# A change to a kernel

A Trainium2 kernel in raw Bass. Each change is traced through the code before it is run; then its result is given, and at the end why.

## The inputs

From the reference program:

~~~python
kernel_name = 'mk_conv_attn_hybrid_d2_conv_nhwc256_r2_b9772a'
~~~

The reference program's inputs, by name, type and shape:

~~~text
x: float32 [8, 32, 32, 128]
L0_conv_dw1: float32 [128]
L0_conv_pw1: float32 [128, 128]
L0_conv_b1: float32 [128]
L0_conv_dw2: float32 [128]
L0_conv_pw2: float32 [128, 128]
L0_conv_b2: float32 [128]
L0_conv_gamma: float32 [1]
L1_attn_W_in: float32 [584, 128]
L1_attn_conv_w: float32 [320, 4]
L1_attn_conv_b: float32 [320]
L1_attn_dt_bias: float32 [8]
L1_attn_A_log: float32 [8]
L1_attn_Dp: float32 [8]
L1_attn_gnorm_w: float32 [256]
L1_attn_norm_w: float32 [128]
L1_attn_W_out: float32 [128, 256]
L1_ffn_router_w: float32 [8, 128]
L1_ffn_w1: float32 [8, 341, 128]
L1_ffn_w2: float32 [8, 128, 341]
L1_ffn_w3: float32 [8, 341, 128]
~~~

## The kernel

This version passes the check below. Parts that the changes do not touch are left out, as marked.

~~~python
import concourse.bass as bass
from concourse import mybir
from contextlib import ExitStack
def conv_attn_ssm_moe(nc, x, xT, dw1, pw1, b1, dw2, pw2, b2, gamma, w_zdt, w_xbc, conv_w, conv_b,
                      dt_bias, a_log, d_skip, gnorm_w, norm_w, w_outT, routerT, w1T, w3T, w2T, out):
    fp32, bf16, f32r = mybir.dt.float32, mybir.dt.bfloat16, mybir.dt.float32r
    ALU, ACT, AX = mybir.AluOpType, mybir.ActivationFunctionType, mybir.AxisListType
    P = 128
    TILES = x.shape[0] // P
    NT = 8
    SEQ = NT * P
    C = x.shape[1]
    H, HD, NS = 8, 32, 32
    DI = H * HD
    TAPS = 4
    LAG = 6
    ATANH = [1.0, 0.33333157962211934, 0.20012429465084794, 0.1398064909942622, 0.14087686162896493]
    E, TOP = 8, 2
    HID = w1T.shape[2]
    HC = [(P * k, min(P, HID - P * k)) for k in range(-(-HID // P))]
    TOKENS = TILES * P
    REGION = TOKENS + P
    SLOTS = TOP * TILES + E
    ROW = C + 2
    GROUP = 4
    DIGITS = GROUP + 2
    PAD = TOP * TOKENS
    LN_EPS, RMS_EPS, FLT_EPS = 1e-5, 1e-5, 1.1920928955078125e-07
    ctx = ExitStack()
    with ctx:
        def sb(name, shape, dt=fp32):
            return ctx.enter_context(nc.sbuf_tensor(name, shape, dt))
        def ps(name, shape, dt=fp32):
            return ctx.enter_context(nc.psum_tensor(name, shape, dt))
        def sem(name):
            return ctx.enter_context(nc.semaphore(name))
# ... lines 37 to 40 left out
        trib, onesb = sb("trib", [P, P], bf16), sb("onesb", [P, P], bf16)
        HP = P // 2
# ... lines 43 to 54 left out
        XT, X = sb("XT", [P, SEQ]), sb("X", [P, NT, C])
        QH, QL = sb("QH", [P, 2, SEQ], f32r), sb("QL", [P, 2, SEQ], f32r)
        V = sb("V", [P, NT, C])
        PR, PT = sb("PR", [P, SEQ]), sb("PT", [P, SEQ])
        NM, RS, RG = sb("NM", [P, NT]), sb("RS", [P, NT]), sb("RG", [P, NT])
        TA = sb("TA", [P, NT, C])
        BN = sb("BN", [P, NT, 6])
        MV = sb("MV", [P, NT, 2])
        st = sb("st", [P, 2, 7, 4])
        XN = sb("XN", [P, 2, C])
        TR = sb("TR", [P, NT, C])
        XNT = sb("XNT", [P, 2 * P])
        XBC = sb("XBC", [P, 3, TAPS - 1 + SEQ])
        CV, TH = sb("CV", [P, 3, 2 * P]), sb("TH", [P, 3, 2 * P])
        SX = sb("SX", [P, 2, 3, 2 * P])
        CTP = sb("CTP", [P, 2, 2 * P])
        TZ = sb("TZ", [P, 2, DI])
        SZ = sb("SZ", [P, 3, 2, DI])
        dts = sb("dts", [P, 10, 2, H])
        DT = sb("DT", [P, 2, 2, H])
        CT = sb("CT", [P, 2, 2, H])
        ECUM, ETOT, DEC = (sb(n, [P, 2, 2, H]) for n in ("ECUM", "ETOT", "DEC"))
# ... lines 77 to 80 left out
        XDT = sb("XDT", [P, 2, DI + HD])
        XW, YO, Y2 = (sb(n, [P, DI]) for n in ("XW", "YO", "Y2"))
        YG = sb("YG", [P, DI])
        BNAT, GT = sb("BNAT", [P, P]), sb("GT", [P, P])
        ED, M = sb("ED", [P, H, P]), sb("M", [P, H, P])
        ST, STE = sb("ST", [P, DI]), sb("STE", [P, DI])
        SQ, SS = sb("SQ", [P, DI]), sb("SS", [P, 1])
        RY = sb("RY", [P, 2, 2])
        YT = sb("YT", [P, 2, P])
# ... lines 90 to 92 left out
        NMN = sb("NMN", [P, 2, NT])
        XA = sb("XA", [P, TOP, NT, ROW])
        rT = sb("rT", [P, E])
        XR, LR = (sb(n, [P, NT, E]) for n in ("XR", "LR"))
        RB = sb("RB", [P, E])
        LG, PB, SA = (sb(n, [P, NT, E]) for n in ("LG", "PB", "SA"))
        OHS = sb("OHS", [P, NT, E], bf16)
        PM = sb("PM", [P, TOP, NT, E])
        OH = sb("OH", [P, TOP, NT, E])
        M8 = sb("M8", [P, NT, 8])
        IX = sb("IX", [P, NT, 8], mybir.dt.uint32)
        IXF = sb("IXF", [P, NT, TOP])
        r8 = sb("r8", [P, 6, NT])
        OFF = sb("OFF", [P, E])
        iota8, ebase = sb("iota8", [P, E]), sb("ebase", [P, E])
        TOK = sb("TOK", [P, NT])
        SLF = sb("SLF", [P, TOP, NT])
        SL = sb("SL", [P, TOP, NT], mybir.dt.uint32)
        ZT = XA[:].rearrange("p a t c -> p (a t) c")
        ZI = sb("ZI", [P, E], mybir.dt.uint32)
        pidx = sb("pidx", [P, 1])
        NTE, CTE = sb("NTE", [P, E]), sb("CTE", [P, E])
        NTI = sb("NTI", [P, E], mybir.dt.int32)
        itile = sb("itile", [P, SLOTS])
        GE = SX[:].rearrange("p a m t -> p (a m t)")[:, 0:SLOTS * E].rearrange("p (t e) -> p t e", e=E)
        TB = sb("TB", [P, 3, SLOTS])
        EXPERT = sb("EXPERT", [P, SLOTS + DIGITS])
        DIGS = sb("DIGS", [P, SLOTS + 1])
        TBI = sb("TBI", [P, 2, SLOTS + 1], mybir.dt.int32)
        W1, W3 = sb("W1", [P, E * HID]), sb("W3", [P, E * HID])
        W2 = sb("W2", [P, E, len(HC), C])
        GX = sb("GX", [P, GROUP, ROW])
        GXT = TA[:, 0:2, :]
        SH = XT[:, 0:2 * HID].rearrange("p (a h) -> p a h", a=2)
        HH = X[:].rearrange("p t c -> p (t c)")[:, 0:2 * HID].rearrange("p (a h) -> p a h", a=2)
        HT = V[:].rearrange("p t c -> p (t c)")[:, 0:2 * len(HC) * P].rearrange("p (a k t) -> p a k t", a=2, t=P)
        YE = sb("YE", [P, GROUP, C])
        DIX = sb("DIX", [P, GROUP, 1], mybir.dt.uint32)
        GATE = sb("GATE", [P, GROUP, 1])
        xg = nc.dram_tensor("rows_by_expert", [E * REGION + E * P, ROW], fp32, kind="Internal").ap()
        zt = nc.dram_tensor("padding_rows", [E * P, ROW], fp32, kind="Internal").ap()
        yg = nc.dram_tensor("results_by_choice", [PAD + 2 * E * P, C], fp32, kind="Internal").ap()
        pX, pY = ps("pX", [P, 2 * 512]), ps("pY", [P, 2 * 512])
        pa, pb, pc, pd = (ps(n, [P, 512]) for n in ("pa", "pb", "pc", "pd"))
        S = {}
# ... lines 138 to 141 left out
        def s(name):
            if name not in S:
                S[name] = sem(name)
            return S[name]
        def upto(eng, name, base, c):
            if not isinstance(base, int):
                eng.wait_ge(s(name), base + c)
            elif base + c > 0:
                eng.wait_ge(s(name), min(base + c, TILES))
        def apart(eng):
            eng.sem_inc(s("apart"), 1)
        class Steps:
            def __init__(self, eng, name, base, c, tiles, per_tile):
                self.eng, self.sem, self.n = eng, s(name), 0
                self.start, self.total = base * per_tile + c * per_tile, tiles * per_tile
            def did(self, ins, last=False):
                self.n += 1
                assert self.n < self.total
                if last:
                    ins.then_inc(self.sem, self.total - self.n + 1)
                    self.n = self.total
                else:
                    ins.then_inc(self.sem, 1)
            def settle(self):
                self.eng.wait_ge(self.sem, self.start + self.n)
            def then(self, ins, last=False):
                self.did(ins, last)
                self.settle()
        def there(base, c):
            return not isinstance(base, int) or 0 <= base + c < TILES
        block = ctx.enter_context(nc.Block())
        def batches(eng, step):
            for i in range(TILES + 2 * NT - 1):
                step(i // NT * NT, i % NT)
        NLOAD = 1 + 4 + 2 + 3 + 3 + 2 + 1 + 1
        @block.sync
        def _(sp):
            def load(dst, src):
                sp.dma_start(dst, src).then_inc(s("loaded"), 16)
# ... lines 181 to 204 left out
            def load_expert(dst, src):
                sp.dma_start(dst, src).then_inc(s("experts_loaded"), 16)
# ... lines 207 to 213 left out
            def load_xT(n):
                sp.wait_ge(s("v_ps"), n * NT)
                sp.dma_start(XT[:], xT[n * P:n * P + P, :]).then_inc(s("xT_loaded"), 16)
# ... lines 217 to 231 left out
            def fetch(t, j):
                row = sp.value_load(TBI[0:1, 0, bass.ds(t + j, 1)], min_val=0, max_val=E * REGION + (E - 1) * P)
                if not (isinstance(t, int) and t == 0):
                    sp.wait_ge(s("gxt_ps"), t + j + 1 - GROUP)
                    sp.wait_ge(s("dix_ready"), t + j + 1 - GROUP)
                sp.dma_start(GX[:, j, :], xg[bass.ds(row, P), :]).then_inc(s(f"gx{j}_loaded"), 16)
# ... lines 238 to 244 left out
            def y_load(b):
                for c_ in range(TOP):
                    src = yg[bass.ds(b * NT * P + c_ * TOKENS, NT * P), :].rearrange("(t p) c -> p t c", p=P)
                    sp.dma_start(Y01[b % len(Y01)][c_], src).then_inc(s(f"y{b % len(Y01)}_loaded"), 16)
# ... lines 249 to 253 left out
        def _(pe):
            mm = nc.tensor.matmul
            def project_q(halves):
                for h in halves:
                    mm(pX[:, 512 * h:512 * h + 512], pw1s[:], XT[:, 512 * h:512 * h + 512], start=True, stop=True).then_inc(s("q_ps"), NT // 2)
            def project_v():
                for j in range(NT):
                    last = mm(pX[:, P * j:P * j + P], XT[:, P * j:P * j + P], pw2s[:], start=True, stop=True)
                last.then_inc(s("v_ps"), NT)
            def step(base, i):
# ... lines 264 to 292 left out
                if front_b:
# ... lines 294 to 298 left out
                    if base == 0 and i == 4:
                        pe.wait_ge(s("woR_ready"), 1)
                    mm(pd[:, 0:DI + H + E], XNT[:, P:2 * P], wz[:], start=True, stop=True).then_inc(s("z_ps"), 1)
                if there(base, e):
                    upto(pe, "m_ready", base, e + 1)
                    upto(pe, "xdt_ready", base, e + 1)
                    if front_b:
                        upto(pe, "xbc01_evac", base, fb + 2)
                    if decays:
                        upto(pe, "cum1", base, d + 2)
                    if i == 3 and there(base, -2 * NT):
                        upto(pe, "places_read", base, -NT)
                    for h in range(H):
                        mm(pc[:, 64 * h:64 * h + 64], M[:, h, :], XDT[:, e % 2, HD * h:HD * h + 64], start=h == 0, stop=False, skip_group_check=True)
                    y_heads = pc[:].rearrange("p (h w) -> p h w", h=H)
# ... lines 314 to 316 left out
                if there(base, k):
                    upto(pe, "bc_ready", base, k + 1)
                    upto(pe, "t_ready", base, o)
                    for m in range(3):
                        last = nc.tensor.transpose(pa[:, P * m:P * m + P], SX[:, par, m, tk], ident[:])
                    mm(pa[:, 3 * P:4 * P], SX[:, par, 2, tk], CTP[:, par, tk], start=True, stop=True, skip_group_check=True).then_inc(s("xs_ready"), 1)
                if there(base, k):
                    upto(pe, "ct3_ready", base, k + 1)
# ... lines 325 to 346 left out
                if front_a:
# ... lines 348 to 351 left out
                    for j in range(2):
                        last = nc.tensor.transpose(pc[:, P * j:P * j + P], XN[:, j, :], ident[:])
                    last.then_inc(s("xnT_ps"), 2)
                if there(base, o):
                    upto(pe, "pt_act", base, o + 1)
# ... lines 357 to 359 left out
                    for j in range(NT):
                        last = mm(pa[:, 0:C], PT[:, P * j:P * j + P], V[:, j, :], start=j == 0, stop=j == NT - 1)
                    last.then_inc(s("o_ps"), 1)
                if there(base, e):
                    upto(pe, "yT_ready", base, e + 1)
                    for m in range(2):
                        last = mm(pb[:, 0:C + E], YT[:, m, :], wo[:, m, :], start=m == 0, stop=m == 1)
                    last.then_inc(s("out_ps"), 1)
                if decays:
                    upto(pe, "c3_ready", base, d + 2)
# ... lines 370 to 372 left out
                if base == 0 and i == 3:
# ... lines 374 to 377 left out
                    for m in range(2):
                        mm(pd[:, 256 + E * m:256 + E * m + E], SQ[:, P * m:P * m + P], rT[:], start=True, stop=True, skip_group_check=True)
                    mm(pd[:, 256 + 2 * E:256 + 3 * E], ones[:], rT[:], start=True, stop=True, skip_group_check=True).then_inc(s("woR_ps"), 1)
                if i == 2 and there(base, -2 * NT):
                    upto(pe, "onehot_ready", base, -NT)
                    upto(pe, "y2_ready", base, e + 1)
                    mm(pc[:, P:P + NT * E], trib[:], OHS[:].rearrange("p a b -> p (a b)"), start=True, stop=False, skip_group_check=True)
                    for j in range(NT):
                        later = pc[:, P + E * j + E:P + E * NT + E].rearrange("p (a b) -> p a b", b=E)
                        last = mm(later, onesb[:], OHS[:, j:j + 1, :].broadcast_to([P, NT - j, E]), start=False, stop=True, skip_group_check=True)
                    last.then_inc(s("places_ps"), NT)
                if i == 0 and there(base, 0):
                    upto(pe, "exp_ready", base, 1)
                    project_v()
# ... lines 392 to 431 left out
            def x_T(t, j):
                j, t = j % GROUP, t + j // GROUP * GROUP
                pe.wait_ge(s(f"gx{j}_loaded"), t * 4 + 16)
                nc.tensor.transpose(pa[:, 0:P], GX[:, j, 0:C], ident[:]).then_inc(s("gxt_ps"), 1)
            def experts_of(t):
                packed = pe.value_load(TBI[0:1, 1, bass.ds(t, 1)], min_val=0, max_val=E ** DIGITS - 1)
                return [packed // E ** j % E for j in range(DIGITS)]
            def hidden(n, par, expert, between):
                pe.wait_ge(s("gxt_ready"), n)
                cols = bass.ds(expert * HID, HID)
                mm(pX[:, 512 * par:512 * par + HID], GXT[:, par, :], W1[:, cols], start=True, stop=True).then_inc(s("h1_ps"), 1)
                between()
                mm(pY[:, 512 * par:512 * par + HID], GXT[:, par, :], W3[:, cols], start=True, stop=True).then_inc(s("h3_ps"), 1)
            def hidden_T(n, par):
                pe.wait_ge(s("hh_ready"), n)
                if not (isinstance(n, int) and n == 1):
                    pe.wait_ge(s("hT_ready"), n - 1)
                for k, (h0, hn) in enumerate(HC):
                    last = nc.tensor.transpose(pc[0:hn, P * k:P * k + P], HH[:, par, h0:h0 + hn], ident[:])
                last.then_inc(s("hT_ps"), 1)
            def result(n, par, expert):
                pe.wait_ge(s("hT_ready"), n)
                if not isinstance(n, int) or n > 2:
                    pe.wait_ge(s("ye_ready"), n - 2)
                for k, (h0, hn) in enumerate(HC):
                    last = mm((pd, pb)[par][:, 0:C], HT[0:hn, par, k, :], W2[0:hn, bass.ds(expert, 1), k, :], start=k == 0, stop=k == len(HC) - 1)
                last.then_inc(s("y_ps"), 1)
            def group(t):
                experts = experts_of(t)
                for j in range(GROUP):
                    def between():
                        if not (isinstance(t, int) and t + j == SLOTS - 1):
                            x_T(t, j + 1)
                        if not (isinstance(t, int) and t + j == 0):
                            hidden_T(t + j, (j - 1) % 2)
                    hidden(t + j + 1, j % 2, experts[2 + j], between)
                    if not (isinstance(t, int) and t + j < 2):
                        result(t + j - 1, j % 2, experts[j])
# ... lines 470 to 479 left out
        def _(act):
            A = nc.scalar.activation
# ... lines 482 to 484 left out
            def take_q(base, halves):
                for h in halves:
                    q = slice(512 * h, 512 * h + 512)
                    act.wait_ge(s("q_ps"), base + NT // 2 + NT // 2 * h)
                    A(QH[:, base // NT % 2, q], pX[:, q], ACT.Identity, bias=pcol[:, 2:3]).then_inc(s("qh_ready"), NT // 2)
            def step(base, i):
# ... lines 491 to 500 left out
                    upto(act, "conv_ready", base, k + 2)
                    upto(act, "sx_ready", base, k)
                    A(TH[:], CV[:], ACT.Tanh).then_inc(s("th_ready"), 2)
                if front_a:
                    upto(act, "norm_ready", base, fa + 2)
                    upto(act, "xnT_ps", base, fa)
                    for j in range(2):
                        last = A(XN[:, j, :], TA[:, fa % NT + j, :], ACT.Identity, bias=st[:, (fa // 2) % 2, 5, 2 + j:3 + j], scale=st[:, (fa // 2) % 2, 4, 2 + j:3 + j])
                    last.then_inc(s("xn_ready"), 2)
                if front_b:
                    for j in range(2):
                        upto(act, "z_ps", base, fb + j + 1)
                        upto(act, "sz_ready", base, fb)
                        A(TZ[:, j, :], (pb, pd)[j][:, 0:DI], ACT.Tanh).then_inc(s("tz_ready"), 1)
                if decays:
                    upto(act, "cum1", base, d + 2)
                    A(ECUM[:, dpar], CT[:, 0], ACT.Exp)
                    A(ETOT[:, dpar], CT[:, 1], ACT.Exp).then_inc(s("ecum_ready"), 2)
                if there(base, i):
                    upto(act, "nm_ready", base, i + 1)
                    upto(act, "pT_ps", base, i)
                    upto(act, "rg_ready", base, i - 1)
                    A(PR[:], pX[:], ACT.Exp, bias=NM[:, i:i + 1], accum_out=RS[:, i:i + 1]).then_inc(s("exp_ready"), 1)
                if i % 2 == 0 and there(base, k):
                    upto(act, "sx_ready", base, k + 2)
# ... lines 526 to 529 left out
                    A(BNAT[:], pa[:, 2 * P:3 * P], ACT.Copy).then_inc(s("bnat_ready"), 1)
                    upto(act, "m_ready", base, k)
                    A(GT[:], pa[:, 3 * P:4 * P], ACT.Copy).then_inc(s("gT_ready"), 1)
                if front_b:
                    upto(act, "nau_ready", base, fb + 2)
                    A(dts[:, 2], dts[:, 1], ACT.Exp).then_inc(s("enau_ready"), 2)
                if there(base, e):
                    upto(act, "yg_ready", base, e + 1)
                    upto(act, "sst_ready", base, e)
                    A(SQ[:], YG[:], ACT.Square, accum_out=SS[:]).then_inc(s("ss_ready"), 1)
                if there(base, k):
                    upto(act, "d_ps", base, k + 1)
                    A(ED[:].rearrange("p h t -> p (h t)"), pY[:], ACT.Exp).then_inc(s("expD_ready"), 1)
                if i == 7 and there(base, -NT):
                    upto(act, "lsub_ready", base, 0)
                    A(PB[:], LG[:], ACT.Exp).then_inc(s("pexp_ready"), NT)
                if there(base, e):
                    upto(act, "yT_ps", base, e + 1)
                    A(YT[:].rearrange("p a b -> p (a b)"), pb[:, 0:DI], ACT.Copy).then_inc(s("yT_ready"), 1)
                if front_a:
                    upto(act, "xnT_ps", base, fa + 2)
                    A(XNT[:], pc[:, 0:2 * P], ACT.Copy).then_inc(s("xnT_ready"), 2)
                if decays:
                    upto(act, "ct3_ps", base, d + 2)
                    A(CT3[0:48, dpar, :], pd[:, :].bitcast(bf16)[0:48, 0:P], ACT.Copy)
                    A(NCT3[0:48, dpar], pd[:, :].bitcast(bf16)[0:48, None, 0:P].broadcast_to([48, 2, P]), ACT.Copy, scale=-1.0).then_inc(s("ct3_ready"), 2)
                    upto(act, "dec_in", base, d + 2)
                    A(DEC[:, dpar], R1b[:], ACT.Exp).then_inc(s("dec_exp"), 2)
# ... lines 558 to 573 left out
                if front_a:
                    fo = (fa % NT) * P + TAPS - 1
                    upto(act, "xbc2_ps", base, fa + 2)
                    A(XBC[:, 2, fo:fo + 256], pY[:, 0:256], ACT.Copy).then_inc(s("xbc2_evac"), 2)
                    upto(act, "xbc01_ps", base, fa + 2)
                    A(XBC[:, 0:2, fo:fo + 256], pc[:].rearrange("p (m t) -> p m t", m=2), ACT.Copy).then_inc(s("xbc01_evac"), 2)
                if i == 7 and there(base, -NT):
                    upto(act, "rstd2_ready", base, 0)
                    if base == NT:
                        act.wait_ge(s("zt_saved"), 32)
# ... lines 584 to 595 left out
            def normed(base, grp):
                for j in range(4 * grp, 4 * grp + 4):
                    last = A(XA[:, 0, j, 0:C], T2[:, base - 2 * NT + j, :], ACT.Identity, bias=rs2[:, 2, j:j + 1], scale=rs2[:, 1, j:j + 1])
                last.then_inc(s("xa_ready"), 4)
# ... lines 600 to 604 left out
            def rows_T(n, par):
                act.wait_ge(s("gxt_ps"), n)
                A(GXT[:, par, :], pa[:, 0:P], ACT.Copy).then_inc(s("gxt_ready"), 1)
            def silu(n, par):
                act.wait_ge(s("h1_ps"), n)
                A(SH[:, par, :], pX[:, 512 * par:512 * par + HID], ACT.Silu).then_inc(s("silu_ready"), 1)
            def gate(t, j):
                n = t + j + 1
                act.wait_ge(s("y_ps"), n)
                act.wait_ge(s("dix_ready"), n)
                if not (isinstance(t, int) and t == 0):
                    act.wait_ge(s(f"ye{j}_scattered"), t * 4)
                A(YE[:, j, :], (pd, pb)[j % 2][:, 0:C], ACT.Copy, scale=GATE[:, j, 0:1]).then_inc(s("ye_ready"), 1)
            def group(t):
                for j in range(GROUP):
                    if not (isinstance(t, int) and t + j == SLOTS - 1):
                        rows_T(t + j + 2, (j + 1) % 2)
                    silu(t + j + 1, j % 2)
                    if j >= 2:
                        gate(t, j - 2)
                    elif not (isinstance(t, int) and t == 0):
                        gate(t - GROUP, GROUP + j - 2)
# ... lines 627 to 640 left out
        def _(pool):
# ... lines 642 to 689 left out
            SPREAD = {(3, 3): (0, 1), (4, 2): (2, 3), (5, 2): (4, 5, 6, 7), (7, 2): (8, 9, 10), (0, 2): (11, 12), (1, 2): (13, 14, 15)}
            norming = {}
            def norm_for_experts(base, a, b):
                upto(pool, "mv2_ready", base, b - NT)
                if a == 0:
                    norming[base] = Steps(pool, "norm2_steps", base, -NT, NT, 2)
                steps, n = norming[base], b - a
                mean1, mean2, var2 = NMN[:, (base // NT + 1) % 2, a:b], MV2[:, a:b, 0], MV2[:, a:b, 1]
                r = lambda k: rs2[:, k, a:b]
                apart(pool)
                g.tensor_tensor(r(3), mean1, mean2, ALU.add)
                steps.then(g.tensor_scalar(r(0), var2, LN_EPS, 1.0, ALU.add, ALU.mult))
                steps.then(g.tensor_tensor(r(1), r(0), mhalf[:, 0:1].broadcast_to([P, n]), ALU.pow))
                g.tensor_tensor(r(0), mean2, r(1), ALU.mult)
                steps.then(g.tensor_tensor(r(3), r(3), r(1), ALU.mult), b == NT)
                apart(pool)
                g.tensor_scalar(r(3), r(3), -1.0, 1.0, ALU.mult, ALU.mult)
                last = g.tensor_scalar(r(2), r(0), -1.0, 1.0, ALU.mult, ALU.mult)
                if b == NT:
                    last.then_inc(s("rstd2_ready"), NT)
            def step(base, i):
# ... lines 711 to 714 left out
                def scatters(place):
                    if there(base, -2 * NT if i > 2 else -3 * NT) and not (last_scatter and i > 2):
                        for j in SPREAD.get((i, place), ()):
                            scatter_rows(j)
# ... lines 719 to 737 left out
                    upto(pool, "state_ps", base, k)
                    g.tensor_tensor(v3(XW), v3(XDT[:, k % 2, :]), b3(DEC), ALU.mult).then_inc(s("xw_ready"), 1)
                scatters(1)
                if there(base, e):
                    upto(pool, "ss_ready", base, e + 1)
                    upto(pool, "t2_ready", base, e)
                    apart(pool)
# ... lines 745 to 759 left out
                if i % 2 == 0 and there(base, fn):
# ... lines 761 to 771 left out
                    g.tensor_tensor(st[:, (fn // 2) % 2, 6, 2:4], st[:, (fn // 2) % 2, 0, 2:4], st[:, (fn // 2) % 2, 4, 2:4], ALU.mult)
                    g.tensor_tensor(st[:, (fn // 2) % 2, 5, 0:4].rearrange("p (a b) -> p a b", a=2), st[:, (fn // 2) % 2, 4, 0:4].rearrange("p (a b) -> p a b", a=2),
                                    NMN[:, (base + fn) // NT % 2, None, fn % NT:fn % NT + 2].broadcast_to([P, 2, 2]), ALU.mult).then_inc(s("norm_ready"), 2)
                if i == 6 and there(base, -NT):
                    norm_for_experts(base, NT - 1, NT)
                if i == 7 and there(base, NT):
                    bias_x(base + NT, 0)
                if i == 3 and there(base, 0) and base > 0:
                    bias_x(base, 1)
            def bias_x(base, h):
                pool.wait_ge(s(f"x{h}_loaded"), 2 * base + 16)
                g.tensor_tensor(X[:, 4 * h:4 * h + 4, :], X[:, 4 * h:4 * h + 4, :], b2b[:, None, :].broadcast_to([P, 4, C]), ALU.add).then_inc(s("x_biased"), 4)
            def scatter_rows(j):
                g.indirect_dma_start(xg, bass.IndirectOffsetOnAxis(ap=SL[:, j // NT, j % NT:j % NT + 1], axis=0), XA[:, j // NT, j % NT, :], None).then_inc(s(f"scattered{j // NT}"), 16)
# ... lines 786 to 790 left out
            def put(t, j):
                pool.wait_ge(s("ye_ready"), t + j + 1)
                apart(pool)
                g.indirect_dma_start(yg, bass.IndirectOffsetOnAxis(ap=DIX[:, j, :], axis=0), YE[:, j, :], None).then_inc(s(f"ye{j}_scattered"), 16)
# ... lines 795 to 798 left out
        def _(dve):
            v = nc.vector
            tt, ts, stt = v.tensor_tensor, v.tensor_scalar, v.scalar_tensor_tensor
            def take_ql(base, halves):
                for h in halves:
                    q = slice(512 * h, 512 * h + 512)
                    dve.wait_ge(s("qh_ready"), base + NT // 2 + NT // 2 * h)
                    stt(QL[:, base // NT % 2, q], pX[:, q], pcol[:, 2:3], QH[:, base // NT % 2, q].bitcast(fp32), ALU.add, ALU.subtract).then_inc(s("q_ready"), NT // 2)
            bc = lambda a: a[:, :, None].broadcast_to([P, NT, E])
            routing = {}
            def logits(base):
                routing[base - NT] = Steps(dve, "route_steps", base, -NT, NT, 4)
                upto(dve, "rstd2_ready", base, 0)
                tt(LG[:], LR[:], bc(rs2[:, 1, :]), ALU.mult)
                routing[base - NT].did(tt(SA[:], bc(rs2[:, 3, :]), RB[:, None, :].broadcast_to([P, NT, E]), ALU.mult))
            def centred(b):
                routing[b].settle()
                routing[b].did(tt(LG[:], LG[:], SA[:], ALU.add))
            def logits_max(b):
                routing[b].settle()
                routing[b].did(v.tensor_reduce(r8[:, 0, :], LG[:], AX.X, ALU.max))
            def below(b):
                routing[b].settle()
                tt(LG[:], LG[:], bc(r8[:, 0, :]), ALU.subtract).then_inc(s("lsub_ready"), NT)
            def sums(b):
                upto(dve, "pexp_ready", b, NT)
                routing[b].did(v.tensor_reduce(r8[:, 1, :], PB[:], AX.X, ALU.add))
            def inverse_sums(b):
                routing[b].settle()
                routing[b].did(v.reciprocal(r8[:, 2, :], r8[:, 1, :]))
            def shares(b):
                routing[b].settle()
                routing[b].did(tt(PB[:], PB[:], bc(r8[:, 2, :]), ALU.mult))
            def best(b, js):
                routing[b].settle()
                apart(dve)
                for j in js:
                    last = v.max(M8[:, j, :], PB[:, j, :])
                routing[b].did(last)
            def best_index(b, js):
                routing[b].settle()
                apart(dve)
                for j in js:
                    last = v.max_index(IX[:, j, :], M8[:, j, :], PB[:, j, :])
                routing[b].did(last)
            def one_hots(b):
                steps = routing[b]
                steps.settle()
                steps.then(v.tensor_copy(IXF[:], IX[:, :, 0:TOP]))
                for c_ in range(TOP):
                    last = tt(OH[:, c_], iota8[:, None, :].broadcast_to([P, NT, E]), bc(IXF[:, :, c_]), ALU.is_equal)
                steps.then(last)
                tt(OHS[:], OH[:, 0], OH[:, 1], ALU.add).then_inc(s("onehot_ready"), NT)
            def both_best(b):
                if b > 0:
                    dve.wait_ge(s("scattered1"), b * 16)
                v.tensor_copy(XA[:, 0, :, C + 1], TOK[:])
                ts(XA[:, 1, :, C + 1], TOK[:], float(TOKENS), None, ALU.add)
                routing[b].did(tt(r8[:, 3, :], M8[:, :, 0], M8[:, :, 1], ALU.add))
            def not_zero(b):
                routing[b].settle()
                routing[b].did(ts(r8[:, 4, :], r8[:, 3, :], 1e-9, None, ALU.add))
                ts(TOK[:], TOK[:], float(NT * P), None, ALU.add)
            def inverse(b):
                routing[b].settle()
                routing[b].did(v.reciprocal(r8[:, 5, :], r8[:, 4, :]))
            def gates(b):
                routing[b].settle()
                for c_ in range(TOP):
                    last = tt(XA[:, c_, :, C], M8[:, :, c_], r8[:, 5, :], ALU.mult)
                last.then_inc(s("xb_ready"), NT)
            def places(b):
                upto(dve, "places_ps", b, NT)
                routing[b].then(tt(SA[:], pc[:, P:P + NT * E].rearrange("p (a b) -> p a b", b=E), OFF[:, None, :].broadcast_to([P, NT, E]), ALU.add))
                tt(OFF[:], pc[:, P + NT * E:P + NT * E + E], OFF[:], ALU.add).then_inc(s("places_read"), NT)
            def rows(b):
                routing[b].then(tt(PM[:], OH[:], SA[:, None, :, :].broadcast_to([P, TOP, NT, E]), ALU.mult))
                routing[b].then(v.tensor_reduce(SLF[:], PM[:], AX.X, ALU.add), True)
                v.tensor_copy(SL[:], SLF[:]).then_inc(s("slots_ready"), NT)
            def step(base, i):
# ... lines 879 to 887 left out
                CUM, TOT = CT[:, 0], CT[:, 1]
                def conv(tap, m):
                    fo = (d % NT) * P
                    return stt(CV[:, m, :], XBC[:, m, fo + tap:fo + tap + 256], cw[:, m, tap:tap + 1], CV[:, m, :], ALU.mult, ALU.add)
                if decays:
                    upto(dve, "cum_ps", base, d + 2)
                    upto(dve, "dec_exp", base, d)
                    tt(CT[:].rearrange("p m a h -> p (m a) h"), pc[:, 0:4 * H].rearrange("p (n h) -> p n h", h=H),
                       hrow[:, 1:2, :].broadcast_to([P, 4, H]), ALU.mult).then_inc(s("cum1"), 2)
                    upto(dve, "cv_evac", base, d + 2)
                    for m in range(3):
                        last = conv(2, m)
                    last.then_inc(s("conv_tap2"), 2)
                if i == 2 and routes:
                    one_hots(b)
                if i == 3 and routes:
                    places(b)
                if there(base, i):
                    upto(dve, "s_ready", base, i + 1)
                    upto(dve, "exp_ready", base, i - NT + 1)
                    v.tensor_reduce(NM[:, i:i + 1], pX[:], AX.X, ALU.max, negate=True).then_inc(s("nm_ready"), 1)
                if i == 3 and routes:
                    rows(b)
                if i % 2 == 0 and there(base, k):
                    upto(dve, "th_ready", base, k + 2)
                    stt(SX[:, par].rearrange("p a b -> p (a b)"), TH[:].rearrange("p a b -> p (a b)"), 1.0, CV[:].rearrange("p a b -> p (a b)"), ALU.add, ALU.mult).then_inc(s("sx_ready"), 2)
# ... lines 914 to 920 left out
                if there(base, e):
# ... lines 922 to 927 left out
                    else:
                        last = v.tensor_copy(v3(Y2), y_heads)
                    last.then_inc(s("y2_ready"), 1)
                if front_b:
                    upto(dve, "u_ready", base, fb + 2)
                    stt(dts[:, 1], dts[:, 0], -1.0, dts[:, 0], ALU.mult, ALU.min).then_inc(s("nau_ready"), 2)
                    ts(dts[:, 3], dts[:, 0], 0.0, None, ALU.max)
                    steps = Steps(dve, "softplus_steps", base, fb, 2, 8)
                if there(base, k):
                    upto(dve, "gT_ready", base, k + 1)
                    upto(dve, "xw_ready", base, k - 1)
                    upto(dve, "ydiag_ps", base, k - 1)
# ... lines 940 to 989 left out
                    upto(dve, "ct3_ps", base, d)
                    v.tensor_copy(C3[:, 0], CUM).then_inc(s("cum2"), 2)
                    tt(R1b[:], TOT, CUM, ALU.subtract).then_inc(s("dec_in"), 2)
                if i == 7 and there(base, -NT):
                    logits(base)
                if decays:
                    upto(dve, "cum2", base, d + 2)
                    tt(R1[:], CUM, C3[:, 0], ALU.subtract).then_inc(s("cum3"), 2)
                if i == 7 and there(base, -NT):
                    centred(base - NT)
                if i == 1 and routes:
                    best_index(b, range(3))
                if decays:
                    upto(dve, "cum3", base, d + 2)
                    v.tensor_copy(C3[:, 1], R1[:]).then_inc(s("cum4"), 2)
                if i == 7 and there(base, -NT):
                    logits_max(base - NT)
                if i == 1 and routes:
                    best_index(b, range(3, 6))
                if decays:
                    upto(dve, "cum4", base, d + 2)
                    tt(C3[:, 2], R1[:], C3[:, 1], ALU.subtract).then_inc(s("c3_ready"), 2)
                if i == 7 and there(base, -NT):
                    below(base - NT)
                if i == 1 and routes:
                    best_index(b, range(6, NT))
                if there(base, k):
                    upto(dve, "expD_ready", base, k + 1)
                    upto(dve, "gT_ready", base, k + 1)
                    upto(dve, "ydiag_ps", base, k)
                    tt(M[:], ED[:], GT[:, None, :].broadcast_to([P, H, P]), ALU.mult).then_inc(s("m_ready"), 1)
                if decays:
                    upto(dve, "conv_tap2", base, d + 2)
                    for m in range(3):
                        last = conv(1, m)
                    last.then_inc(s("conv_tap1"), 2)
                if there(base, o):
                    upto(dve, "rg_ready", base, o + 1)
                    upto(dve, "o_ps", base, o + 1)
                    if o % 4 == 0:
                        upto(dve, "x_biased", base, o + 4)
                    stt(TA[:, o % NT, :], pa[:, 0:C], RG[:, o % NT:o % NT + 1], X[:, o % NT, :], ALU.mult, ALU.add).then_inc(s("t_ready"), 1)
                if there(base, e):
                    upto(dve, "out_ps", base, e + 1)
                    upto(dve, "ry_ready", base, e + 1)
                    upto(dve, "tr_ready", base, e + 1)
                    stt(LR[:, e % NT, :], pb[:, C:C + E], RY[:, 1, 0:1], XR[:, e % NT, :], ALU.mult, ALU.add)
                    t2 = T2[:, base + e, :]
                    stt(t2, pb[:, 0:C], RY[:, 1, 0:1], TR[:, e % NT, :], ALU.mult, ALU.add).then_inc(s("t2_ready"), 1)
                if i in (4, 6) and there(base, NT):
                    take_ql(base + NT, [i // 6])
                if there(base, o):
                    upto(dve, "t_ready", base, o + 1)
                    v.bn_stats(BN[:, o % NT, :], TA[:, o % NT, :]).then_inc(s("bn_ready"), 1)
                if there(base, e):
                    upto(dve, "t2_ready", base, e + 1)
                    apart(dve)
                    v.bn_stats(BN2[:, e % NT, :], t2).then_inc(s("bn2_ready"), 1)
                if decays:
                    upto(dve, "conv_tap1", base, d + 2)
                    for m in range(3):
                        last = conv(0, m)
# ... lines 1052 to 1059 left out
                    dve.wait_ge(s("woR_ps"), 1)
                    v.tensor_copy(wo[:, :, C:], pd[:, 256:256 + 2 * E].rearrange("p (m e) -> p m e", m=2))
                    v.tensor_copy(RB[:], pd[:, 256 + 2 * E:256 + 3 * E]).then_inc(s("woR_ready"), 1)
                if there(base, k) and k % NT != 0:
                    upto(dve, "state_ps", base, k + 1)
                    upto(dve, "y2_ready", base, k)
                    tt(v3(YO), v3(pd), b3(ECUM), ALU.mult).then_inc(s("yo_ready"), 1)
                if there(base, e):
                    if e % NT == 0:
# ... lines 1069 to 1131 left out
            def gated(n, par):
                dve.wait_ge(s("silu_ready"), n)
                dve.wait_ge(s("h3_ps"), n)
                tt(HH[:, par, :], SH[:, par, :], pY[:, 512 * par:512 * par + HID], ALU.mult).then_inc(s("hh_ready"), 1)
            def turned(n, par):
                dve.wait_ge(s("hT_ps"), n)
                v.tensor_copy(HT[:, par].rearrange("p k t -> p (k t)"), pc[:, 0:P * len(HC)]).then_inc(s("hT_ready"), 1)
            def take_gates(t, j):
                dve.wait_ge(s(f"gx{j}_loaded"), t * 4 + 16)
                if not (isinstance(t, int) and t == 0):
                    dve.wait_ge(s(f"ye{j}_scattered"), t * 4)
                v.tensor_copy(DIX[:, j, :], GX[:, j, C + 1:C + 2])
                v.tensor_copy(GATE[:, j, :], GX[:, j, C:C + 1]).then_inc(s("dix_ready"), 1)
            def group(t):
                for j in range(GROUP):
                    if not (isinstance(t, int) and t + j == 0):
                        turned(t + j, (j - 1) % 2)
                    gated(t + j + 1, j % 2)
                    take_gates(t, j)
# ... lines 1151 to 1161 left out
def kernel(**inputs):
# ... lines 1163 to 1190 left out
    for name, v in laid_out.items():
        v = _np.ascontiguousarray(v)
        arrays[f"in_{name}_dram"] = v
        args.append(nc.dram_tensor(f"in_{name}_dram", v.shape, _mybir.dt.from_np(v.dtype), kind="ExternalInput").ap())
    out = nc.dram_tensor("out_dram", (batch * height * width, chans), _mybir.dt.from_np(x.dtype), kind="ExternalOutput").ap()
# ... lines 1196 to 1199 left out
~~~

## The check

Each version is built for the chip and then run in the instruction-level simulator with its race detector on. The run must end, and the outputs must be finite and agree with the reference within bounds. A version can fail by a data race, a semaphore race, a deadlock, NaN or inf, wrong values, a read of memory that it has not written, or a refusal by the build. The simulator fills memory that was never written with NaN and refuses most reads of bytes that still belong to an earlier tile.

## Change 1, to the kernel above

~~~diff
--- before.py
+++ after.py
@@ -306,8 +306,6 @@
                         upto(pe, "xbc01_evac", base, fb + 2)
                     if decays:
                         upto(pe, "cum1", base, d + 2)
-                    if i == 3 and there(base, -2 * NT):
-                        upto(pe, "places_read", base, -NT)
                     for h in range(H):
                         mm(pc[:, 64 * h:64 * h + 64], M[:, h, :], XDT[:, e % 2, HD * h:HD * h + 64], start=h == 0, stop=False, skip_group_check=True)
                     y_heads = pc[:].rearrange("p (h w) -> p h w", h=H)
@@ -360,6 +358,13 @@
                     for j in range(NT):
                         last = mm(pa[:, 0:C], PT[:, P * j:P * j + P], V[:, j, :], start=j == 0, stop=j == NT - 1)
                     last.then_inc(s("o_ps"), 1)
+                if i == 2 and there(base, -2 * NT):
+                    upto(pe, "onehot_ready", base, -NT)
+                    mm(pb[:, 2 * P + 2 * E:2 * P + 2 * E + NT * E], trib[:], OHS[:].rearrange("p a b -> p (a b)"), start=True, stop=False, skip_group_check=True)
+                    for j in range(NT):
+                        later = pb[:, 2 * P + E * j + 3 * E:2 * P + E * NT + 3 * E].rearrange("p (a b) -> p a b", b=E)
+                        last = mm(later, onesb[:], OHS[:, j:j + 1, :].broadcast_to([P, NT - j, E]), start=False, stop=True, skip_group_check=True)
+                    last.then_inc(s("places_ps"), NT)
                 if there(base, e):
                     upto(pe, "yT_ready", base, e + 1)
                     for m in range(2):
@@ -378,14 +383,6 @@
                     for m in range(2):
                         mm(pd[:, 256 + E * m:256 + E * m + E], SQ[:, P * m:P * m + P], rT[:], start=True, stop=True, skip_group_check=True)
                     mm(pd[:, 256 + 2 * E:256 + 3 * E], ones[:], rT[:], start=True, stop=True, skip_group_check=True).then_inc(s("woR_ps"), 1)
-                if i == 2 and there(base, -2 * NT):
-                    upto(pe, "onehot_ready", base, -NT)
-                    upto(pe, "y2_ready", base, e + 1)
-                    mm(pc[:, P:P + NT * E], trib[:], OHS[:].rearrange("p a b -> p (a b)"), start=True, stop=False, skip_group_check=True)
-                    for j in range(NT):
-                        later = pc[:, P + E * j + E:P + E * NT + E].rearrange("p (a b) -> p a b", b=E)
-                        last = mm(later, onesb[:], OHS[:, j:j + 1, :].broadcast_to([P, NT - j, E]), start=False, stop=True, skip_group_check=True)
-                    last.then_inc(s("places_ps"), NT)
                 if i == 0 and there(base, 0):
                     upto(pe, "exp_ready", base, 1)
                     project_v()
@@ -501,21 +498,11 @@
                     upto(act, "conv_ready", base, k + 2)
                     upto(act, "sx_ready", base, k)
                     A(TH[:], CV[:], ACT.Tanh).then_inc(s("th_ready"), 2)
-                if front_a:
-                    upto(act, "norm_ready", base, fa + 2)
-                    upto(act, "xnT_ps", base, fa)
-                    for j in range(2):
-                        last = A(XN[:, j, :], TA[:, fa % NT + j, :], ACT.Identity, bias=st[:, (fa // 2) % 2, 5, 2 + j:3 + j], scale=st[:, (fa // 2) % 2, 4, 2 + j:3 + j])
-                    last.then_inc(s("xn_ready"), 2)
                 if front_b:
                     for j in range(2):
                         upto(act, "z_ps", base, fb + j + 1)
                         upto(act, "sz_ready", base, fb)
                         A(TZ[:, j, :], (pb, pd)[j][:, 0:DI], ACT.Tanh).then_inc(s("tz_ready"), 1)
-                if decays:
-                    upto(act, "cum1", base, d + 2)
-                    A(ECUM[:, dpar], CT[:, 0], ACT.Exp)
-                    A(ETOT[:, dpar], CT[:, 1], ACT.Exp).then_inc(s("ecum_ready"), 2)
                 if there(base, i):
                     upto(act, "nm_ready", base, i + 1)
                     upto(act, "pT_ps", base, i)
@@ -530,6 +517,16 @@
                     A(BNAT[:], pa[:, 2 * P:3 * P], ACT.Copy).then_inc(s("bnat_ready"), 1)
                     upto(act, "m_ready", base, k)
                     A(GT[:], pa[:, 3 * P:4 * P], ACT.Copy).then_inc(s("gT_ready"), 1)
+                if front_a:
+                    upto(act, "norm_ready", base, fa + 2)
+                    upto(act, "xnT_ps", base, fa)
+                    for j in range(2):
+                        last = A(XN[:, j, :], TA[:, fa % NT + j, :], ACT.Identity, bias=st[:, (fa // 2) % 2, 5, 2 + j:3 + j], scale=st[:, (fa // 2) % 2, 4, 2 + j:3 + j])
+                    last.then_inc(s("xn_ready"), 2)
+                if decays:
+                    upto(act, "cum1", base, d + 2)
+                    A(ECUM[:, dpar], CT[:, 0], ACT.Exp)
+                    A(ETOT[:, dpar], CT[:, 1], ACT.Exp).then_inc(s("ecum_ready"), 2)
                 if front_b:
                     upto(act, "nau_ready", base, fb + 2)
                     A(dts[:, 2], dts[:, 1], ACT.Exp).then_inc(s("enau_ready"), 2)
@@ -540,9 +537,6 @@
                 if there(base, k):
                     upto(act, "d_ps", base, k + 1)
                     A(ED[:].rearrange("p h t -> p (h t)"), pY[:], ACT.Exp).then_inc(s("expD_ready"), 1)
-                if i == 7 and there(base, -NT):
-                    upto(act, "lsub_ready", base, 0)
-                    A(PB[:], LG[:], ACT.Exp).then_inc(s("pexp_ready"), NT)
                 if there(base, e):
                     upto(act, "yT_ps", base, e + 1)
                     A(YT[:].rearrange("p a b -> p (a b)"), pb[:, 0:DI], ACT.Copy).then_inc(s("yT_ready"), 1)
@@ -577,6 +571,9 @@
                     A(XBC[:, 2, fo:fo + 256], pY[:, 0:256], ACT.Copy).then_inc(s("xbc2_evac"), 2)
                     upto(act, "xbc01_ps", base, fa + 2)
                     A(XBC[:, 0:2, fo:fo + 256], pc[:].rearrange("p (m t) -> p m t", m=2), ACT.Copy).then_inc(s("xbc01_evac"), 2)
+                if i == 7 and there(base, -NT):
+                    upto(act, "lsub_ready", base, 0)
+                    A(PB[:], LG[:], ACT.Exp).then_inc(s("pexp_ready"), NT)
                 if i == 7 and there(base, -NT):
                     upto(act, "rstd2_ready", base, 0)
                     if base == NT:
@@ -738,6 +735,8 @@
                     upto(pool, "state_ps", base, k)
                     g.tensor_tensor(v3(XW), v3(XDT[:, k % 2, :]), b3(DEC), ALU.mult).then_inc(s("xw_ready"), 1)
                 scatters(1)
+                if i == 7 and there(base, -NT):
+                    norm_for_experts(base, NT - 1, NT)
                 if there(base, e):
                     upto(pool, "ss_ready", base, e + 1)
                     upto(pool, "t2_ready", base, e)
@@ -772,8 +771,6 @@
                     g.tensor_tensor(st[:, (fn // 2) % 2, 6, 2:4], st[:, (fn // 2) % 2, 0, 2:4], st[:, (fn // 2) % 2, 4, 2:4], ALU.mult)
                     g.tensor_tensor(st[:, (fn // 2) % 2, 5, 0:4].rearrange("p (a b) -> p a b", a=2), st[:, (fn // 2) % 2, 4, 0:4].rearrange("p (a b) -> p a b", a=2),
                                     NMN[:, (base + fn) // NT % 2, None, fn % NT:fn % NT + 2].broadcast_to([P, 2, 2]), ALU.mult).then_inc(s("norm_ready"), 2)
-                if i == 6 and there(base, -NT):
-                    norm_for_experts(base, NT - 1, NT)
                 if i == 7 and there(base, NT):
                     bias_x(base + NT, 0)
                 if i == 3 and there(base, 0) and base > 0:
@@ -869,9 +866,10 @@
                 last.then_inc(s("xb_ready"), NT)
             def places(b):
                 upto(dve, "places_ps", b, NT)
-                routing[b].then(tt(SA[:], pc[:, P:P + NT * E].rearrange("p (a b) -> p a b", b=E), OFF[:, None, :].broadcast_to([P, NT, E]), ALU.add))
-                tt(OFF[:], pc[:, P + NT * E:P + NT * E + E], OFF[:], ALU.add).then_inc(s("places_read"), NT)
+                routing[b].did(tt(SA[:], pb[:, 2 * P + 2 * E:2 * P + 2 * E + NT * E].rearrange("p (a b) -> p a b", b=E), OFF[:, None, :].broadcast_to([P, NT, E]), ALU.add))
+                tt(OFF[:], pb[:, 2 * P + 2 * E + NT * E:2 * P + 3 * E + NT * E], OFF[:], ALU.add)
             def rows(b):
+                routing[b].settle()
                 routing[b].then(tt(PM[:], OH[:], SA[:, None, :, :].broadcast_to([P, TOP, NT, E]), ALU.mult))
                 routing[b].then(v.tensor_reduce(SLF[:], PM[:], AX.X, ALU.add), True)
                 v.tensor_copy(SL[:], SLF[:]).then_inc(s("slots_ready"), NT)
@@ -898,16 +896,10 @@
                     for m in range(3):
                         last = conv(2, m)
                     last.then_inc(s("conv_tap2"), 2)
-                if i == 2 and routes:
-                    one_hots(b)
-                if i == 3 and routes:
-                    places(b)
                 if there(base, i):
                     upto(dve, "s_ready", base, i + 1)
                     upto(dve, "exp_ready", base, i - NT + 1)
                     v.tensor_reduce(NM[:, i:i + 1], pX[:], AX.X, ALU.max, negate=True).then_inc(s("nm_ready"), 1)
-                if i == 3 and routes:
-                    rows(b)
                 if i % 2 == 0 and there(base, k):
                     upto(dve, "th_ready", base, k + 2)
                     stt(SX[:, par].rearrange("p a b -> p (a b)"), TH[:].rearrange("p a b -> p (a b)"), 1.0, CV[:].rearrange("p a b -> p (a b)"), ALU.add, ALU.mult).then_inc(s("sx_ready"), 2)
@@ -928,11 +920,15 @@
                     else:
                         last = v.tensor_copy(v3(Y2), y_heads)
                     last.then_inc(s("y2_ready"), 1)
+                if i == 3 and routes:
+                    rows(b)
                 if front_b:
                     upto(dve, "u_ready", base, fb + 2)
                     stt(dts[:, 1], dts[:, 0], -1.0, dts[:, 0], ALU.mult, ALU.min).then_inc(s("nau_ready"), 2)
                     ts(dts[:, 3], dts[:, 0], 0.0, None, ALU.max)
                     steps = Steps(dve, "softplus_steps", base, fb, 2, 8)
+                if i == 2 and routes:
+                    one_hots(b)
                 if there(base, k):
                     upto(dve, "gT_ready", base, k + 1)
                     upto(dve, "xw_ready", base, k - 1)
@@ -990,27 +986,19 @@
                     upto(dve, "ct3_ps", base, d)
                     v.tensor_copy(C3[:, 0], CUM).then_inc(s("cum2"), 2)
                     tt(R1b[:], TOT, CUM, ALU.subtract).then_inc(s("dec_in"), 2)
-                if i == 7 and there(base, -NT):
-                    logits(base)
                 if decays:
                     upto(dve, "cum2", base, d + 2)
                     tt(R1[:], CUM, C3[:, 0], ALU.subtract).then_inc(s("cum3"), 2)
-                if i == 7 and there(base, -NT):
-                    centred(base - NT)
                 if i == 1 and routes:
                     best_index(b, range(3))
                 if decays:
                     upto(dve, "cum3", base, d + 2)
                     v.tensor_copy(C3[:, 1], R1[:]).then_inc(s("cum4"), 2)
-                if i == 7 and there(base, -NT):
-                    logits_max(base - NT)
                 if i == 1 and routes:
                     best_index(b, range(3, 6))
                 if decays:
                     upto(dve, "cum4", base, d + 2)
                     tt(C3[:, 2], R1[:], C3[:, 1], ALU.subtract).then_inc(s("c3_ready"), 2)
-                if i == 7 and there(base, -NT):
-                    below(base - NT)
                 if i == 1 and routes:
                     best_index(b, range(6, NT))
                 if there(base, k):
@@ -1018,11 +1006,15 @@
                     upto(dve, "gT_ready", base, k + 1)
                     upto(dve, "ydiag_ps", base, k)
                     tt(M[:], ED[:], GT[:, None, :].broadcast_to([P, H, P]), ALU.mult).then_inc(s("m_ready"), 1)
+                if i == 7 and there(base, -NT):
+                    logits(base)
                 if decays:
                     upto(dve, "conv_tap2", base, d + 2)
                     for m in range(3):
                         last = conv(1, m)
                     last.then_inc(s("conv_tap1"), 2)
+                if i == 7 and there(base, -NT):
+                    centred(base - NT)
                 if there(base, o):
                     upto(dve, "rg_ready", base, o + 1)
                     upto(dve, "o_ps", base, o + 1)
@@ -1035,9 +1027,11 @@
                     upto(dve, "tr_ready", base, e + 1)
                     stt(LR[:, e % NT, :], pb[:, C:C + E], RY[:, 1, 0:1], XR[:, e % NT, :], ALU.mult, ALU.add)
                     t2 = T2[:, base + e, :]
+                    if i == 2 and routes:
+                        places(b)
                     stt(t2, pb[:, 0:C], RY[:, 1, 0:1], TR[:, e % NT, :], ALU.mult, ALU.add).then_inc(s("t2_ready"), 1)
-                if i in (4, 6) and there(base, NT):
-                    take_ql(base + NT, [i // 6])
+                if i == 7 and there(base, -NT):
+                    logits_max(base - NT)
                 if there(base, o):
                     upto(dve, "t_ready", base, o + 1)
                     v.bn_stats(BN[:, o % NT, :], TA[:, o % NT, :]).then_inc(s("bn_ready"), 1)
@@ -1045,6 +1039,8 @@
                     upto(dve, "t2_ready", base, e + 1)
                     apart(dve)
                     v.bn_stats(BN2[:, e % NT, :], t2).then_inc(s("bn2_ready"), 1)
+                if i == 7 and there(base, -NT):
+                    below(base - NT)
                 if decays:
                     upto(dve, "conv_tap1", base, d + 2)
                     for m in range(3):
@@ -1060,6 +1056,8 @@
                     dve.wait_ge(s("woR_ps"), 1)
                     v.tensor_copy(wo[:, :, C:], pd[:, 256:256 + 2 * E].rearrange("p (m e) -> p m e", m=2))
                     v.tensor_copy(RB[:], pd[:, 256 + 2 * E:256 + 3 * E]).then_inc(s("woR_ready"), 1)
+                if i in (4, 6) and there(base, NT):
+                    take_ql(base + NT, [i // 6])
                 if there(base, k) and k % NT != 0:
                     upto(dve, "state_ps", base, k + 1)
                     upto(dve, "y2_ready", base, k)
~~~

### Trace

1. The hunks in order.
 - PE, before the y heads: the wait on `places_read` at i == 3 goes.
 - PE: the places matmuls move from pc columns 128.. (after the `out_ps` part) to pb columns 2P+2E = 272.., between the `o_ps` group and the `yT_ready` wait; the wait on `y2_ready` goes.
 - ACT: the XN pair (`xn_ready`) and ECUM/ETOT (`ecum_ready`) move behind PR and GT; the PB exp (`pexp_ready`) moves behind the XBC copies.
 - Pool: `norm_for_experts(base, NT-1, NT)` moves from the end of i == 6 to the middle of i == 7.
 - DVE `places`: reads pb 272..336 and 336..344, `then` becomes `did`, `places_read` is no longer incremented; `rows` gains a settle.
 - DVE order: `one_hots` later in i == 2, `places` into i == 2 between LR and t2, `rows` later in i == 3; `logits`, `centred`, `logits_max`, `below` later in i == 7; `take_ql` later in i 4 and 6.

2. Ranges in pb. One bank holds 512 fp32. E = 8, NT = 8, P = 128: the first matmul writes 272..335. `later` for j runs 256+8j+24 = 280+8j to 256+64+24 = 344. For j = 0 that is 280..344, 64 columns, NT-0 = 8 blocks; for j = 7 it is 336..344, one block. The reads 272..336 and 336..344 match the old layout (128.., 192..200) shifted by 144. Shapes close.

3. Accumulation bits. The first matmul has start=True, which clears the bits of all pb over the four quadrants, then sets 272..335. Columns 336..343 have clear bits; j = 0 overwrites them and sets them, and j = 1..7 add. The Trainium skill's PSUM page says a start clears bits, not data, over the whole bank. Is another pb group open across it? The pb users printed are z (TZ from pb/pd), the YT transposes (pb[:, 0:DI]), `out_ps` (pb[:, 0:C+E]) and, later, the expert results. C = 128 (P-wide project_v), DI = 256. The out group opens with start=m == 0 after the places group and finishes in two matmuls: it clears bits of the places group, already complete, and leaves data. The YT transposes are before `yT_ready`, so complete and with no accumulation pending. No open group is cut.

4. Do other pb writers overlap columns 272..343 while `places` has not read? z for j = 0 writes pb; the printed pd form is `pd[:, 0:DI + H + E]` = 0..271, so pb presumably has the same span, ending at 272 exactly, which is why 2P+2E was chosen. Out writes 0..135. YT transposes write 0..255. None of the printed shapes touches 272..343. Other left-out pb uses (PE lines 325 to 346) are not visible; partly left out: kernel, step.

5. Bank conflict: is anyone reading pb while PE writes places? Readers of pb: ACT TZ j=0 (z), ACT YT copy of `yT_ps`, DVE LR and t2, left-out DVE readers of z and u. The PE places matmuls wait only on `onehot_ready`. In the old position they used pc and waited for `y2_ready` because DVE reads pc through y_heads. Now at i == 2 the order on PE is: z, y heads, xs_ready, left-out lines (the YT transposes into pb with `yT_ps`), pt_act, o, places, then `yT_ready` wait, out.

6. Take the YT copy. ACT does `upto(act, "yT_ps", base, e + 1)` then reads `pb[:, 0:DI]` and increments `yT_ready`. PE places sits before `upto(pe, "yT_ready", base, e + 1)`. So the question is whether PE has issued the YT transposes of tile e before the places matmuls. `yT_ps` must be produced before PE's `yT_ready` wait in the same step, since `out_ps` for e needs it, and YT depends on Y2 from the same step's heads. The transposes must be either in lines 325 to 346 or 357 to 359, or 348 to 351, all before `for j in range(NT)` of the o group. No printed line between the o matmuls and the `yT_ready` wait issues them.

7. Therefore on PE: transposes into pb, `yT_ps`, ..., places into pb, wait `yT_ready`. ACT reads pb on `yT_ps`. What orders the ACT read ahead of the places matmuls? Candidates: `onehot_ready`, `pt_act`, `xnT` waits, `bnat`/`xn_ready`. The first: `onehot_ready` comes from DVE `one_hots(b)`, at i == 2 now after `nau_ready` and before `gT_ready`; it does not wait on YT. The `pt_act` wait (PT evacuated by ACT, o+1): PT copies on ACT are in left-out lines 558 to 573 or elsewhere.

8. ACT program order in the step: left-out 491 to 500, TH, TZ, PR, left-out 526 to 529, BNAT, GT, XN, ECUM, enau, SQ, ED (`expD_ready`), YT copy, XNT (`xnT_ready`), CT3 (`ct3_ready`), DEC (`dec_exp`), left-out 558 to 573, XBC copies. ACT is strict FIFO, so any ACT increment after the YT copy that PE waits for before places would order it. Is `pt_act` such? PT half comes from pT_ps transposes of PR; the left-out lines 558 to 573 sit after DEC and before XBC, where a PT copy by ACT (its name `pt_act`) is a plausible place. PE's pt_act wait for o + 1, with o the current attention output, precedes o matmuls. With the pT copy after YT copy in ACT order, the wait `upto(pe, "pt_act", base, o + 1)` would cover the YT copy of the same step if o's copy is made in this step.

9. What is o? DVE runs `rg_ready` at o + 1, and `upto(act, "rg_ready", base, i - 1)` before the PR of tile i; `pT_ps` at i is awaited before the PR of i. PE `t_ready` at o precedes pa transposes. `if o % 4 == 0: x_biased o+4` and X bias for base is at i == 7 (h 0) of the previous batch and i == 3 (h 1) of this one. With h 1 issued at the end of i == 3, o = 4 runs at i ≥ 4, so likely o = i or i - 1. If o = i, pt_act of o needs PR of i, whose transposes are in this step and whose ACT copy follows in FIFO: late, in 558 to 573. If o = i - 1, the copy could be a step earlier. `norm_ready` for the pair fa, fn and `RS[:, i]`, `rg_ready ≥ i - 1` at PR(i), `pT_ps ≥ i`: PR(i-1) transposes done before PR(i) overwrites. RG of tile i-1 may be pending while PR(i) begins; this is consistent with o = i as well, since RS(i-2) only must be consumed. LAG and `project_v` at i == 0 after `exp_ready` 1 with V then read by o: the V of the current base is projected at i == 0 near the end, after the o matmuls in PE order. So at i == 0 the o group uses the old V, which means o = i - 1 (o = -1 is the last tile of the previous batch).

10. With o = i - 1, pt_act(o+1 = i) is the copy of PT(i-1). PR(i-1) was computed in step i-1; `upto(act, "pT_ps", base, i)` before PR(i) demands that its transposes were issued before PR(i) is possible. The ACT copy of PT(i-1) may lie in 558 to 573 of step i-1 or i. If in step i, at that position it follows the YT copy and closes; PE transposing PR(i-1) in lines 325 to 346 of step i would however have to precede S(i) exp, as PR(i) waits for it. Since PX for S(i) and PR(i) stand early in ACT's step, the transposes of i-1 could be either side. This deciding placement is left out.

11. Another orderer: `front_a` is for pairs. `XNT` writes and `xnT_ps` for fa happen on odd or even i; `xn_ready` still comes earlier than YT and gives nothing. The DVE side: is pb read by DVE for LR/t2 of e-1 before places? PE's waits on `t2_ready` or `y2_ready` before the YT transposes guard that in the passing code; places follows them, so that read closes. The TZ read also precedes, through the transposes' guards on pb.

12. DVE reads `places` after LR; `upto places_ps` is satisfied before `out_ps`, since PE issues places earlier. So pb is quiet: out follows places in PE, DVE reads after `out_ps`. The next pb writer waits on `t2_ready`, incremented by the t2 op after `places`; DVE FIFO completion in order makes the dropped `places_read` safe. The old pc hazard is gone with it.

13. Deadlock check at i == 2: `one_hots` needs only routing; PE places wait on `onehot_ready` follows the o group; DVE before `one_hots` needs y2, u, none after places. Closed. At i == 7, `rstd2_ready` from Pool mid-step needs `mv2_ready` of 0, from the previous step; `logits` follows M. ACT PB after XBC; the DVE `sums` wait is at i == 0 or later since `below` ends late in i == 7. No cycle.

14. Steps counts: `then` became `did`, then `rows` settles: same n. OFF is read by SA's op and overwritten by the next op, a WAR on one in-order engine. OFF's own next use is a batch away. SA is settled before PM. `b == there(base, e)` at i == 2: routes with e = i - LAG-like; for the last batches `there(base, e)` may be false while `routes` is true. The loop is `TILES + 2*NT - 1`, so base = TILES+NT is reached. There at i == 2 PE still computes places for base-2NT, but e = base + 2 - LAG or so = TILES + 4 in that drain batch: `there(base, e)` is False.

15. Follow it. y heads at i == 3 formerly had its `places_read` wait inside `there(base, e)`, hence only when both ran. Now `places(b)` is nested under DVE's `if there(base, e)`. For routes with b = base - 2*NT = TILES - NT at base = TILES + NT, i == 2: e is at most i offset, so base + e ≥ TILES unless e < -NT. mv2 for the whole previous batch is due by i == 7, where `rstd2_ready` is used, so e ≥ -NT. Thus `places` is skipped for the last routed batch, while `rows(b)` at i == 3 still runs if the step is the general one. `batches` may be replaced for drains, but i reaches (TILES+2NT-2)//NT*NT = TILES+NT with i up to 6, so i == 2 and 3 occur.

16. Effect: SA is still `bc(rs2)*RB` from `logits` of that batch, PM = OH*SA, SLF garbage, SL converted from small, possibly negative floats. The rest of the steps: route_steps lacks one `did`, but `rows` ends with last=True, filling the total, so no hang. The scatter would use wrong slots for the last batch, and OFF lacks the last counts. Unless unseen lines call `places` for that batch, the last NT tiles route wrongly. Does `routes` hold there? PE has `i == 2 and there(base, -2 * NT)`, true; DVE's `routes` definition is left out but must match it.

17. Does an ordering fault come earlier? The ACT YT read against places in step 8 depends on unseen copies; the skip in step 15 is certain if e is as derived. In that skipped batch DVE never waits for `places_ps`; a missing SA write gives out-of-place slots: SL from values such as 0.3 or -0.2, finite, near row 0, so rows overwrite expert 0's. Repeated indices within one scatter also collide: 128 partitions writing the same row. The simulator may report wrong values or racing writes; two scatters to the same rows of xg with nothing between them would be overlapping DRAM writes.

18. Weighing: the skip strikes only in the drain batch; the YT/places bank overlap, if pt_act comes from the prior step, strikes at the first routed i == 2. e in step i has YT copy by ACT between `yT_ps` and `yT_ready`, and places is placed before that very wait, with only the o matmuls between. The first fault is conditional on placement; the drain fault gives wrong slots. The forecast leans to wrong values, with a race as second choice.

Verdict before the run: it gives wrong values (chance of passing: 14 in 100).

### Result

The version failed with a data race.

~~~text
PsumBankConflict: PSUM bank conflict (core 0): PE WRITE(pb) and the earlier Activation READ(pb) both use PSUM bank 5, partitions 0-31, and nothing orders them: the earlier instruction is Activation instruction #273 and engine PE is only synchronized with Activation instructions through #269.
Prior Instruction I-7636 : ACT Activation wait:S[yT_ps]>=12 out=[dt.float32@YT_set:[[256, 128], [1, 256]]] in=[dt.float32@pb_set:[[512, 128], [1, 256]], 0, 1, 0] func=ActivationFunctionType.Copy  update:S[yT_ready]++1
Current Instruction I-1785 :  PE Matmult wait:S[onehot_ready]>=8 out=[dt.float32@pb_set+272:[[512, 128], [1, 64]]] in=[dt.bfloat16@OHS_set:[[64, 128], [1, 64]], dt.bfloat16@trib_set:[[128, 128], [1, 128]]] start_tensor_calc=True stop_tensor_calc=False tile_size=(128, 128) tile_position=(0, 0) 
~~~

## Trying a fix

Steps 7 and 18 found it: PE's `pb_set+272` write waits `onehot_ready`>=8, while Activation #273 reads pb (`yT_ps`>=12); PE knows Activation only through #269. Places must wait for `yT_ready`, count 12. Step 15's skipped drain `places(b)` needs an `elif`, keeping its reads behind `out_ps` elsewhere.

~~~diff
--- before.py
+++ after.py
@@ -361,4 +361,5 @@
                 if i == 2 and there(base, -2 * NT):
                     upto(pe, "onehot_ready", base, -NT)
+                    upto(pe, "yT_ready", base, e + 1)
                     mm(pb[:, 2 * P + 2 * E:2 * P + 2 * E + NT * E], trib[:], OHS[:].rearrange("p a b -> p (a b)"), start=True, stop=False, skip_group_check=True)
                     for j in range(NT):
@@ -1031,4 +1032,6 @@
                         places(b)
                     stt(t2, pb[:, 0:C], RY[:, 1, 0:1], TR[:, e % NT, :], ALU.mult, ALU.add).then_inc(s("t2_ready"), 1)
+                elif i == 2 and routes:
+                    places(b)
                 if i == 7 and there(base, -NT):
                     logits_max(base - NT)
~~~

The added count is one that PE already awaits directly afterwards, so it adds no cycle, and `upto` caps it at TILES in the drain. There the `elif` consumes the last batch's places; no out group is then open in pb. PM's settle in `rows` also covers the OFF update. The remaining risk is a left-out pb user, or a race from the other moved operations that this conflict hid. Chance of passing: 80 in 100.

The patched version failed with a data race.

~~~text
RaceCondition: Single-core race (core 0)
WRITE(OFF) without proper synchronization with prior op READ(OFF) which is DVE instruction #509, but this WRITE is only synchronized with DVE instructions through #504.
Prior Instruction I-13201 : DVE TensorTensor wait:S[places_ps]>=8 out=[dt.float32@SA_set:[[64, 128], [1, 64]]] in=[dt.float32@pb_set+272:[[512, 128], [1, 64]], dt.float32@OFF_set:[[8, 128], [0, 8], [1, 8]]] op=AluOpType.add  update:S[route_steps]++1
Current Instruction I-13202 : DVE TensorTensor out=[dt.float32@OFF_set:[[8, 128], [1, 8]]] in=[dt.float32@pb_set+336:[[512, 128], [1, 8]], dt.float32@OFF_set:[[8, 128], [1, 8]]] op=AluOpType.add 
~~~

### A second try, on top of the first

The PSUM conflict is gone; the new message shows a second fault that it hid, and the first patch left this line alone. In `places`, DVE #509 reads OFF, writes SA and increments `route_steps`. The next instruction, I-13202, writes OFF with no wait and is synchronized only through #504. Change 1 replaced `routing[b].then` by `did`, so the settle that separated the two now comes only in `rows`, a step later. In-order issue does not satisfy the detector, contrary to step 14. The repair has to wait for SA's increment before OFF is overwritten. `then` supplies exactly that wait without altering the count. The moved `logits` has the same hazard on LR, but `centred` settles before LR is rewritten, so it needs no mending.

~~~diff
--- before.py
+++ after.py
@@ -868,5 +868,5 @@
             def places(b):
                 upto(dve, "places_ps", b, NT)
-                routing[b].did(tt(SA[:], pb[:, 2 * P + 2 * E:2 * P + 2 * E + NT * E].rearrange("p (a b) -> p a b", b=E), OFF[:, None, :].broadcast_to([P, NT, E]), ALU.add))
+                routing[b].then(tt(SA[:], pb[:, 2 * P + 2 * E:2 * P + 2 * E + NT * E].rearrange("p (a b) -> p a b", b=E), OFF[:, None, :].broadcast_to([P, NT, E]), ALU.add))
                 tt(OFF[:], pb[:, 2 * P + 2 * E + NT * E:2 * P + 3 * E + NT * E], OFF[:], ALU.add)
             def rows(b):
~~~

`then` waits on DVE's own `route_steps` increment, which needs no other engine once `places_ps` has arrived, so it cannot deadlock; counts stay equal and the settle in `rows` becomes harmless. Later batches read OFF after DVE waits on later increments, including `t2_ready`. In the drain, the settle after PM covers the OFF write. The remaining risk is another same-engine pair or a left-out pb access whose separating wait moved with change 1. Chance of passing: 79 in 100.

The patched version passed the check.

The passing run confirms the two patches together; the patched version was not run on a chip. Both are real waits and cure the faults. The first gives up placing the matmuls ahead of PE's `yT_ready` wait, and the second gives up the change's `did` in `places`; the move to `pb` and the other moves stay. The `elif` rests on the left-out definition of `routes`, and no run tested it alone. "One that PE already awaits directly afterwards" fails in the drain: that wait is under `if there(base, e):`.

## Why change 1 failed

A TensorE write and another engine's access conflict by bank and partitions, whichever columns they touch. Before the change these matmuls wrote `pc`, behind the `yT_ready` wait, and a `y2_ready` wait covered DVE's read of that bank through `y_heads`.

The second fault has its own rule: between two VectorE instructions like these, the race detector wants the overwrite ordered after the read before it by a wait or an explicit drain. No run shows whether a chip would go wrong on this pair. The passing kernel's `then` in `places` gave OFF that wait.

A chip is exposed to the bank conflict. The Trainium skill's PSUM page measured a TensorE write against a ScalarE read in one bank and quadrant, disjoint columns included: `PSUM_COLLISION` and mostly wrong read data when they overlap.

The trace in hindsight. Steps 6 and 7 found the exact pair, but steps 8 to 10 left it open because a PT copy had "a plausible place" behind the YT copy. Steps 17 and 18 then ranked it second. The printed order was stronger evidence: the wait made for this copy stands directly after the new matmuls, and no printed wait before them covers it. Step 12's "pb is quiet" looked at PE and DVE and forgot the ACT reader.

Step 14 saw the read and the overwrite of OFF and let them pass as "a WAR on one in-order engine". The second run refused exactly that.

The ranking also broke on time: the bank conflict is met at base 16, while the skipped `places(b)` belongs to the drain. That skip looks real, though no run shows it. The message's 12 gives e = -5, so base + e at base = TILES + NT is TILES + 3, not step 14's TILES + 4. `there(base, e)` is false while `rows(b)` still runs, provided `routes` holds. The patched version calls `places(b)` there through its `elif`.

To carry over. When matmuls move into another PSUM bank, list every other engine's access to that bank in the partitions that the matmuls write, and find the waits that order each one before or after them, directly or through another engine. Disjoint columns do not help, and a wait placed just after the new write does not cover it. When a `then` becomes a `did`, check what the instructions before the next settling wait overwrite, not only who reads the result.
